# A change to a kernel

A Trainium2 kernel in raw Bass. Each change is traced through the code before it is run; then its result is given, and at the end why.

## The inputs

From the reference program:

~~~python
kernel_name = 'mk_adj_preln_d1_adj_r2_0f634a'
_drawn_inputs = setup_inputs
def setup_inputs(seed: int=0):
    np.random.seed(seed)
    _w = jnp.asarray
    def _rec_inputs():
        import jax
        import jax.numpy as jnp
        _gk = jax.random.key(seed)
        x = -0.0005207 + 1.001 * jax.random.normal(jax.random.fold_in(_gk, 1), (4096, 128), jnp.float32)
        _w = (1.0 + jnp.arange(4096, dtype=jnp.float32)) ** (-0.5)
        _w = _w / _w.mean()
        _pij = jnp.clip(0.000488281 * _w[:, None] * _w[None, :], 0.0, 1.0)
        _a = jax.random.uniform(jax.random.fold_in(_gk, 2), (4096, 4096)) < _pij
        adj = _a.astype(jnp.int32)
        return (x, adj)
    x, adj = _rec_inputs()
    def _L0_gnn_setup():
        import jax, jax.numpy as jnp
        import numpy as np
        MIN_NORM = 1e-15
        EPS = 1e-07
        MASK_FILL = -9000000000000000.0
        def logmap0(x, c):
            K = 1.0 / c
            sqrtK = K ** 0.5
            y = x[:, 1:]
            y_norm = jnp.clip(jnp.linalg.norm(y, axis=-1, keepdims=True), MIN_NORM)
            theta = jnp.clip(x[:, :1] / sqrtK, 1.0 + EPS)
            res = sqrtK * jnp.arccosh(theta) * y / y_norm
            return jnp.concatenate([jnp.zeros_like(x[:, :1]), res], axis=1)
        def proj(x, c):
            K = 1.0 / c
            y = x[:, 1:]
            x0 = jnp.sqrt(K + jnp.sum(y * y, axis=-1, keepdims=True))
            return jnp.concatenate([x0, y], axis=1)
        def expmap0(u, c):
            K = 1.0 / c
            sqrtK = K ** 0.5
            x = u[:, 1:]
            x_norm = jnp.clip(jnp.linalg.norm(x, axis=-1, keepdims=True), MIN_NORM)
            theta = x_norm / sqrtK
            res = jnp.concatenate([sqrtK * jnp.cosh(theta), sqrtK * jnp.sinh(theta) * x / x_norm], axis=1)
            return proj(res, c)
        key = jax.random.key(seed)
        k1, k2, k3, k4, k5 = jax.random.split(key, 5)
        N, D_in, D_out = (4096, 128, 128)
        x = jax.random.normal(k1, (N, D_in), dtype=jnp.float32)
        adj = jax.random.randint(k2, (N, N), 0, 2, dtype=jnp.int32)
        W_gcn = jax.random.normal(k3, (D_in - 1, D_out - 1), dtype=jnp.float32)
        std_w = 1.414 * (2.0 / (D_out + D_out)) ** 0.5
        W_att = jax.random.normal(k4, (D_out, D_out), dtype=jnp.float32) * std_w
        std_a = 1.414 * (2.0 / (2 * D_out + 1)) ** 0.5
        a_att = jax.random.normal(k5, (2 * D_out, 1), dtype=jnp.float32) * std_a
        return {'x': x, 'adj': adj, 'k': 1, 'W_gcn': W_gcn, 'W_att': W_att, 'a_att': a_att}
    _L0_gnn_all = _L0_gnn_setup()
    _L0_gnn_in = {k: v for k, v in _L0_gnn_all.items() if k in ('W_gcn', 'W_att', 'a_att')}
    del _L0_gnn_all
    return {'x': x, 'adj': adj, 'L0_gnn_W_gcn': _L0_gnn_in['W_gcn'], 'L0_gnn_W_att': _L0_gnn_in['W_att'], 'L0_gnn_a_att': _L0_gnn_in['a_att']}
def setup_inputs(seed=0):
    import zlib
    import numpy as np
    out = dict(_drawn_inputs(seed))
    spreads = {}
    factors = {}
    for name, (base, spread) in spreads.items():
        noise = np.random.default_rng([zlib.crc32(name.encode()), seed]).standard_normal(out[name].shape)
        drawn = base * np.exp(spread * noise) if base else spread * noise
        out[name] = jnp.asarray(drawn.astype(out[name].dtype))
    for name, factor in factors.items():
        out[name] = (out[name] * factor).astype(out[name].dtype)
    return out
~~~

## The kernel

This version passes the check below. Parts that the changes do not touch are left out, as marked.

~~~python
import concourse.bass as bass
from concourse import mybir
from contextlib import ExitStack
P = 128
N = 4096
F = 128
TILES = N // P
SLOT = 4096
SLOTS = 8
RING = 4
WIDE, NARROW = 8, 4
WIDES, NARROWS = 3, 2
GROUPS = WIDES + NARROWS
CHUNKS = TILES * N // SLOT
BANK = 512
BT = BANK // F
QUARTERS = 4
QT = TILES // QUARTERS
EPS = 2.0 ** -23
ROOT_EPS = (EPS * (EPS + 2.0)) ** 0.5
G_SCALE = 512.0
class Chain:
    def __init__(self, eng, sem):
        self.eng, self.sem, self.base, self.n = eng, sem, 0, 0
    def __call__(self, ins):
        self.n += 1
        ins.then_inc(self.sem, 1)
        self.eng.wait_ge(self.sem, self.base + self.n)
    def enter(self, it, per):
        self.before, self.per = self.n, per
        self.base, self.n = it * per + self.before, 0
    def leave(self, trips):
        assert self.n == self.per, self.n
        self.base, self.n = 0, self.before + trips * self.per
def layer(nc, x, adj, wg, wgT, wa, waT, a, out):
    f32, i32, bf16, f16 = mybir.dt.float32, mybir.dt.int32, mybir.dt.bfloat16, mybir.dt.float16
    ALU, ACT, AX = mybir.AluOpType, mybir.ActivationFunctionType, mybir.AxisListType
    ctx = ExitStack()
    with ctx:
        def sb(name, shape, dt=f32):
            return ctx.enter_context(nc.sbuf_tensor("sb_" + name, shape, dt))
        def sem(name):
            return ctx.enter_context(nc.semaphore(name))
        raw = sb("raw", [P, SLOTS, SLOT], i32)
        mask = sb("mask", [P, RING, SLOT], bf16)
# ... lines 46 to 83 stand in the diff
        zr = sb("zr", [1, WIDE * P], bf16)
        rden = col("rden", WIDE)
        s1, s2, erw, ey = col("s1", WIDE), col("s2", WIDE), col("erw", 2 * WIDE), col("ey", 2 * WIDE)
        eth, etm, ez, ew, elw, ef = (col(n, WIDE) for n in ("eth", "etm", "ez", "ew", "elw", "ef"))
        exn, eep, een, esh, ech = (col(n, WIDE) for n in ("exn", "eep", "een", "esh", "ech"))
        bank = [ctx.enter_context(nc.psum_tensor(f"bank{b}", [P, 512], f32)) for b in range(8)]
        acc = bank[0:2]
        E = [bank[b][:, :].rearrange("p (t f) -> p t f", f=F) for b in (2, 3)]
        junk = [bank[b][:, :].rearrange("p (t f) -> p t f", f=F) for b in (4, 5)]
# ... lines 93 to 116 stand in the diff
        erw_ready, ey_ready, ez_ready = sem("erw_ready"), sem("ey_ready"), sem("ez_ready")
        elw_ready, ef_ready, eexp_ready, o_ready = sem("elw_ready"), sem("ef_ready"), sem("eexp_ready"), sem("o_ready")
        o_stored = sem("o_stored")
        dve_step, act_step = sem("dve_step"), sem("act_step")
        def quarter(k):
            return slice(k * QT, (k + 1) * QT)
        block = ctx.enter_context(nc.Block())
        @block.sync
        def _(sp):
            for k in range(QUARTERS):
                sp.dma_start(xs[:, quarter(k), :], x[:, quarter(k), :]).then_inc(x_in[k], 16)
                if k == 0:
                    sp.wait_ge(v_copied, 1)
                    sp.dma_start(wge[1:P, 1:F], wg).then_inc(w_in, 16)
            def load(n, s):
                sp.dma_start(raw[:, s, :], adj[n]).then_inc(adj_in[s], 16)
            def store(grp, t0, nt):
                sp.wait_ge(o_ready, grp + 1)
# ... lines 135 to 142 stand in the diff
                load(SLOTS + s, s)
            with sp.Fori(1, WIDES) as g:
                for s in range(SLOTS):
                    sp.wait_ge(masks_ready, g * SLOTS + s + 1)
                    load(g * SLOTS + SLOTS + s, s)
                store(g - 1, (g - 1) * WIDE, WIDE)
            store(WIDES - 1, (WIDES - 1) * WIDE, WIDE)
            for n in range(NARROWS):
                store(WIDES + n, WIDES * WIDE + n * NARROW, NARROW)
# ... lines 152 to 165 stand in the diff
                for b in range(2):
                    r = slice(k * QT + b * BT, k * QT + (b + 1) * BT)
# ... lines 168 to 208 stand in the diff
            act.activation(lw2[:, :], w2[:, :], ACT.Ln).then_inc(ln_done, 1)
            act.wait_ge(d_ready, 1)
            act.activation(pp[:, :], dd[:, :], ACT.Exp, bias=negD[:, :]).then_inc(p_ready, 1)
# ... lines 212 to 218 stand in the diff
                    cols = slice(n * BANK, (n + 1) * BANK)
                    act.activation(numT[:, cols], acc[b][:, :], ACT.Copy)
                    last = act.activation(zr[:, cols], acc[b][0:1, :], ACT.Relu, bias=1.0, scale=-1e34)
                last.then_inc(num_ready, 1)
                act.wait_ge(mn_ready, grp + 1)
                act.activation(mn[:, 0:nt, :], mn[:, 0:nt, :], ACT.Exp).then_inc(ex_ready, 1)
                act.wait_ge(em_ready, grp + 1)
                for t in range(nt):
                    last = act.activation(junk[t // BT][:, t % BT, 1:F], hp[:, t, 1:F], ACT.Square,
                                          accum_out=s1[:, t:t + 1])
                last.then_inc(s1_ready, 1)
                act.wait_ge(erw_ready, grp + 1)
                act.activation(ey[:, 0:2 * nt], erw[:, 0:2 * nt], ACT.Sqrt)
                act.activation(eth[:, 0:nt], erw[:, 0:nt], ACT.Sqrt, bias=1.0).then_inc(ey_ready, 1)
                act.wait_ge(ez_ready, grp + 1)
                act.activation(elw[:, 0:nt], ez[:, 0:nt], ACT.Ln, bias=1.0).then_inc(elw_ready, 1)
                act.wait_ge(ef_ready, grp + 1)
                for t in range(nt):
                    last = act.activation(hp[:, t, 1:F], hp[:, t, 1:F], ACT.Sigmoid, scale=ef[:, t:t + 1])
                step(last)
                for t in range(nt):
                    last = act.activation(junk[t // BT][:, t % BT, 1:F], hp[:, t, 1:F], ACT.Square,
                                          accum_out=s2[:, t:t + 1])
                step(last)
                step(act.activation(exn[:, 0:nt], s2[:, 0:nt], ACT.Sqrt))
                act.activation(eep[:, 0:nt], exn[:, 0:nt], ACT.Exp)
                act.activation(een[:, 0:nt], exn[:, 0:nt], ACT.Exp, scale=-1.0).then_inc(eexp_ready, 1)
            with act.Fori(0, WIDES) as g:
                step.enter(g, 3)
                finish(g, WIDE, (0, 1), (g + 1) * SLOTS)
                step.leave(WIDES)
            for n in range(NARROWS):
                finish(WIDES + n, NARROW, (n,), CHUNKS - (NARROWS - 1 - n) * (CHUNKS - WIDES * SLOTS) // NARROWS)
# ... lines 252 to 314 stand in the diff
            dve.sem_inc(root_arg, 1)
            step(dve.tensor_scalar(t1[:, :], n2[:, :], 1.0 / 42.0, 1.0, ALU.mult, ALU.add))
# ... lines 317 to 323 stand in the diff
            dve.wait_ge(exps_done, 1)
            step(dve.tensor_tensor(t2[:, :], ep[:, :], en[:, :], ALU.subtract))
            step(dve.tensor_scalar(t2[:, :], t2[:, :], 0.5, None, ALU.mult))
            step(dve.scalar_tensor_tensor(t2[:, :], n2[:, :], 0.25, t2[:, :], ALU.is_ge, ALU.mult))
            step(dve.tensor_tensor(sh[:, :], t1[:, :], t2[:, :], ALU.add))
            step(dve.tensor_scalar(sh[:, :], sh[:, :], ROOT_EPS, None, ALU.max))
# ... lines 330 to 336 stand in the diff
            step(dve.tensor_tensor(z[:, :], sh[:, :], t2[:, :], ALU.add))
            step(dve.tensor_scalar(t1[:, :], z[:, :], 1.0, None, ALU.add))
            dve.tensor_scalar(w[:, :], t1[:, :], 2.0 ** 60, None, ALU.min)
            step(dve.tensor_scalar(w2[:, :], t1[:, :], 2.0 ** -60, 1.0, ALU.mult, ALU.max))
            dve.sem_inc(ln_arg, 1)
            log1p_factor(z[:, :], t2[:, :])
            step(dve.tensor_tensor(t2[:, :], t2[:, :], coef[:, :], ALU.mult))
            dve.wait_ge(ln_done, 2)
# ... lines 345 to 360 stand in the diff
            dve.wait_ge(p_ready, 1)
            step(dve.tensor_scalar(pw2[:, :].bitcast(i32), pp[:, :].bitcast(i32), 0x7F800000, None,
                                   ALU.bitwise_and))
            step(dve.tensor_scalar(qq[:, :].bitcast(i32), pp[:, :].bitcast(i32), 0x007FFFFF, 0x3F800000,
# ... lines 365 to 389 stand in the diff
                w = nt * P
                for n in range(tiles):
                    cols = slice(n * w, (n + 1) * w)
                    j = chunk * tiles + n
                    last = dve.tensor_scalar(mask[:, s % RING, cols], raw[:, s, cols], 0.0, pw2[:, j:j + 1],
                                             ALU.is_gt, ALU.mult)
                last.then_inc(masks_ready, 1)
            def divide(grp, nt):
                dve.wait_ge(e_ready, grp + 1)
                for n in range(nt // BT):
                    last = dve.reciprocal(rden[:, n * BT:(n + 1) * BT], E[n][:, :, 0])
                step(last)
                dve.wait_ge(o_stored, grp * 16 + 16)
                for n in range(nt // BT):
                    r = slice(n * BT, (n + 1) * BT)
                    last = dve.tensor_tensor(hp[:, r, :], E[n], rden[:, r].unsqueeze(2).to_broadcast([P, BT, F]),
                                             ALU.mult)
                step(last)
                dve.tensor_scalar(mn[:, 0:nt, :], hp[:, 0:nt, :], 0.0, None, ALU.min).then_inc(mn_ready, 1)
            def elu(grp, nt):
                dve.wait_ge(ex_ready, grp + 1)
                dve.scalar_tensor_tensor(hp[:, 0:nt, :], mn[:, 0:nt, :], -1.0, hp[:, 0:nt, :], ALU.add,
                                         ALU.max).then_inc(em_ready, 1)
            def root_args(grp, nt):
                dve.wait_ge(s1_ready, grp + 1)
                step(dve.tensor_scalar(erw[:, 0:nt], s1[:, 0:nt], ROOT_EPS ** 2, None, ALU.max))
                dve.tensor_scalar(erw[:, nt:2 * nt], s1[:, 0:nt], 1e-30, None, ALU.max).then_inc(erw_ready, 1)
            def log_arg(grp, nt):
                dve.wait_ge(ey_ready, grp + 1)
                step(dve.tensor_scalar(etm[:, 0:nt], eth[:, 0:nt], 1.0, None, ALU.add))
                step(dve.reciprocal(etm[:, 0:nt], etm[:, 0:nt]))
                step(dve.tensor_tensor(etm[:, 0:nt], erw[:, 0:nt], etm[:, 0:nt], ALU.mult))
                dve.tensor_tensor(ez[:, 0:nt], ey[:, 0:nt], etm[:, 0:nt], ALU.add).then_inc(ez_ready, 1)
            def log_scale(grp, nt):
                dve.wait_ge(ez_ready, grp + 1)
                log1p_factor(ez[:, 0:nt], ew[:, 0:nt])
                step(dve.reciprocal(etm[:, 0:nt], ey[:, nt:2 * nt]))
                step(dve.tensor_tensor(ew[:, 0:nt], ew[:, 0:nt], etm[:, 0:nt], ALU.mult))
                dve.wait_ge(elw_ready, grp + 1)
                dve.tensor_tensor(ef[:, 0:nt], ew[:, 0:nt], elw[:, 0:nt], ALU.mult).then_inc(ef_ready, 1)
            def output(grp, nt, t0):
                dve.wait_ge(eexp_ready, grp + 1)
                step(dve.tensor_scalar(exn[:, 0:nt], exn[:, 0:nt], 1e-15, None, ALU.max))
                dve.reciprocal(exn[:, 0:nt], exn[:, 0:nt])
                dve.tensor_tensor(ech[:, 0:nt], eep[:, 0:nt], een[:, 0:nt], ALU.add)
                step(dve.tensor_tensor(esh[:, 0:nt], eep[:, 0:nt], een[:, 0:nt], ALU.subtract))
                step(dve.scalar_tensor_tensor(esh[:, 0:nt], esh[:, 0:nt], 0.5, exn[:, 0:nt], ALU.mult, ALU.mult))
                for t in range(nt):
                    dve.scalar_tensor_tensor(hp[:, t, 1:F], hp[:, t, 1:F], esh[:, t:t + 1],
# ... lines 439 to 462 stand in the diff
                g = WIDES + n
                nt, t0 = (WIDE, (WIDES - 1) * WIDE) if n == 0 else (NARROW, (g - 1 - WIDES) * NARROW + WIDES * WIDE)
                for c in range(chunks):
                    masks(WIDES, n * chunks + c, c, NARROW, SLOT // (NARROW * P))
                    if c == 0:
                        divide(g - 1, nt)
                        elu(g - 1, nt)
                    elif c == 1:
                        root_args(g - 1, nt)
                        log_arg(g - 1, nt)
                        log_scale(g - 1, nt)
                    elif c == 2:
                        output(g - 1, nt, t0)
            g = GROUPS - 1
            divide(g, NARROW)
            elu(g, NARROW)
            root_args(g, NARROW)
            log_arg(g, NARROW)
            log_scale(g, NARROW)
            output(g, NARROW, TILES - NARROW)
        @block.tensor
# ... lines 484 to 531 stand in the diff
                        for i, b in enumerate(banks):
                            at = n * nt * P + i * BANK
                            last = pe.matmul(acc[b][:, :], g[:, j, :], mask[:, s % RING, at:at + BANK],
                                             start=(j == 0 and part == 0), stop=(j == TILES - 1 and part == 1))
                last.then_inc(masks_used, 1)
            def attend(grp, nt):
                pe.wait_ge(num_ready, grp + 1)
                for t in range(nt):
                    e = E[t // BT][:, t % BT, :]
                    rows = slice(t * P, (t + 1) * P)
                    pe.matmul(e, numT[:, rows], wae[:, :], start=True, stop=False)
# ... lines 543 to 556 stand in the diff
                for c in range(chunks):
                    gather(WIDES, n * chunks + c, c, NARROW, SLOT // (NARROW * P), (n,))
            attend(GROUPS - 1, NARROW)
STEPS = 14
def kernel(**inputs):
    import numpy as np
    import concourse.bacc as bacc
    from concourse.bass_utils import run_bass_kernel_spmd
    f = np.ascontiguousarray
    adj = np.asarray(inputs["adj"]).reshape(P, TILES, P, TILES)
    chunks, done = [], 0
    for nt in [WIDE] * WIDES + [NARROW] * NARROWS:
        tiles = SLOT // (nt * P)
        group = adj[:, done:done + nt].reshape(P, nt, P, TILES // tiles, tiles)
        chunks.append(group.transpose(3, 2, 4, 1, 0).reshape(-1, P, SLOT))
# ... lines 572 to 574 left out
    arrays = {
        "x": f(inputs["x"]).reshape(P, TILES, F),
        "adj": f(adj),
        "wg": f(wg), "wgT": f(wg.T), "wa": f(wa), "waT": f(wa.T),
        "a": f(np.asarray(inputs["L0_gnn_a_att"]).reshape(2, F).T),
# ... lines 580 to 583 left out
    out = nc.dram_tensor("out", (P, TILES * F), mybir.dt.float32, kind="ExternalOutput").ap()
    layer(nc, *args, out)
    r = run_bass_kernel_spmd(nc, [arrays], core_ids=[0])
    return r.results[0]["out"].reshape(N, F)
~~~

## The check

Each version is built for the chip and then run in the instruction-level simulator with its race detector on. The run must end, and the outputs must be finite and agree with the reference within bounds. A version can fail by a data race, a semaphore race, a deadlock, NaN or inf, wrong values, a read of memory that it has not written, or a refusal by the build. The simulator fills memory that was never written with NaN and refuses most reads of bytes that still belong to an earlier tile. The race detector takes semaphore waits and drains, with what follows from them, as order. Queue order serves between TensorE's matmuls and transposes, except in the row-tile case below; on another engine it does not order a compute instruction's write after an earlier compute instruction's read, whatever the distance. It also counts as data races, when nothing orders them, two engines on one PSUM bank and 32-partition quadrant, reads included; two matmuls from different row tiles of one tiling mode into one bank and quadrant; and two Pool instructions in which different Q7 cores both read or both write the same 16 partitions, the cores being counted from each operand's start partition. A wait on an engine's compute instruction covers its earlier compute instructions. Most reads of SBUF or PSUM bytes last written under another tensor's name are refused, padding included.

## Change 1, to the kernel above

~~~diff
--- before.py
+++ after.py
@@ -46,38 +46,41 @@
         xs = sb("xs", [P, TILES, F])
         ghi = sb("ghi", [P, TILES, F], f16)
         glo = sb("glo", [P, TILES, F], f16)
-        u = raw[:, SLOTS - 2, :].bitcast(f32).rearrange("p (t f) -> p t f", f=F)
-        pw = raw[:, SLOTS - 1, :].bitcast(f32).rearrange("p (t f) -> p t f", f=F)
         half = RING // 2
-        tmp, uT = (mask[:, h * half:(h + 1) * half, :].rearrange("p a w -> p (a w)").bitcast(f32).rearrange(
+        u, pw = (mask[:, h * half:(h + 1) * half, :].rearrange("p a w -> p (a w)").bitcast(f32).rearrange(
             "p (t f) -> p t f", f=F) for h in range(2))
+        tmp = raw[:, SLOTS - 1, :].bitcast(f32).rearrange("p (t f) -> p t f", f=F)
+        nat = ghi[:, :, :].rearrange("p (b s t) f -> p b s t f", b=2, s=2)
+        uT = glo[:, :, :].rearrange("p (b s t) f -> p b s t f", b=2, s=2)
         hp = sb("hp", [P, WIDE, F])
         mn = sb("mn", [P, WIDE, F])
         numT = mn[:, :, :].rearrange("p t f -> p (t f)")
-        ident, wge, wgeT, waTs = (hp[:, n, :] for n in range(4))
+        wge, wgeT, waTs, idf = (hp[:, n, :] for n in range(4))
+        ident = hp[:, 4, 0:F // 2].bitcast(f16)
+        wrest = hp[:, 5, :]
+        stats = hp[:, 6:8, :].rearrange("p t f -> p (t f)")[:, 0:6 * TILES].rearrange("p (t s) -> p t s", s=6)
+        wparts = sb("wparts", [P, 3, F], bf16)
         spare = numT
         ones = sb("ones", [3, P])
         wae = sb("wae", [P, F])
         a2 = sb("a2", [P, 2])
         v2 = sb("v2", [P, 2])
-        ws = sb("ws", [P, 1])
         def short(n):
             return spare[:, n * TILES:(n + 1) * TILES]
         def col(name, n=TILES, dt=f32):
             return sb(name, [P, n], dt)
-        mean, var, usum, psum2, u0 = (short(n) for n in range(5))
-        rr = col("rr", 2 * TILES)
-        y = col("y", 2 * TILES)
+        mean, var, usum, psum2, rstd = (short(n) for n in range(5))
+        rr = spare[:, 26 * TILES:28 * TILES]
+        y = spare[:, 28 * TILES:30 * TILES]
         tm, z, w, lw, lw2, w2, n2, ep, en, sh, coef = (short(n) for n in range(5, 16))
-        nn, rn, t1, t2 = col("nn"), col("rn"), col("t1"), col("t2")
-        sd = col("sd", 2 * TILES)
-        ss, dd = sd[:, 0:TILES], sd[:, TILES:]
-        kap, pp, pw2, qq, gs = col("kap"), col("pp"), col("pw2"), col("qq"), col("gs")
+        nn, rn, t1, t2, kap, dd, pp, qq, iq, gs = (short(n) for n in range(16, 26))
+        pw2 = col("pw2")
         ext = col("ext", 3)
         extT = sb("extT", [3, 1])
         exd = sb("exd", [3, 3])
         exb = col("exb", 3)
         negD = col("negD", 1)
+        hr = sb("hr", [1, F])
         hs = col("hs", 1)
         R = sb("R", [1, 3, F], bf16)
         rf = sb("rf", [1, F])
@@ -93,24 +96,27 @@
         pT = bank[0:4]
         pP = bank[4:6]
         misc = bank[6]
-        pV, pW, pS = misc[:, 0:2], misc[:, 2:4], misc[:, 32:64]
+        pV, pW = misc[:, 0:2], misc[:, 2:4]
         pE, pB = bank[7][0:3, 0:P], bank[7][:, 256:259]
-        pH, pR = bank[4][:, 0:1], bank[5][0:1, 0:F]
+        pH, pC, pR = bank[6][0:1, 128:128 + F], bank[7][:, 384:385], bank[6][0:1, 384:384 + F]
         adj_in = [sem(f"adj_in{s}") for s in range(SLOTS)]
         x_in = [sem(f"x_in{k}") for k in range(QUARTERS)]
         w_in = sem("w_in")
         zeroed, id_ready = sem("zeroed"), sem("id_ready")
-        centred, squared, var_taken, u_ready = sem("centred"), sem("squared"), sem("var_taken"), sem("u_ready")
+        rstd_arg, rstd_ready, normed, u_ready = sem("rstd_arg"), sem("rstd_ready"), sem("normed"), sem("u_ready")
+        hi_made, nat_ready = sem("hi_made"), sem("nat_ready")
         u_squared, u_taken, uT_made, uT_ready = sem("u_squared"), sem("u_taken"), sem("uT_made"), sem("uT_ready")
         v_made, v_copied, w_made, w_copied = sem("v_made"), sem("v_copied"), sem("w_made"), sem("w_copied")
-        p_made, p_copied, p_squared = sem("p_made"), sem("p_copied"), sem("p_squared")
+        split = sem("split")
+        p_made, p_squared = sem("p_made"), sem("p_squared")
         root_arg, root_done = sem("root_arg"), sem("root_done")
         ln_arg, ln_done, exps_done = sem("ln_arg"), sem("ln_done"), sem("exps_done")
-        kap_ready, ext_ready, extT_made = sem("kap_ready"), sem("ext_ready"), sem("extT_made")
+        ext_ready, extT_made = sem("ext_ready"), sem("extT_made")
         exd_ready, exb_made, d_ready, p_ready = sem("exd_ready"), sem("exb_made"), sem("d_ready"), sem("p_ready")
-        h_summed, hs_ready, r_made, r_ready = sem("h_summed"), sem("hs_ready"), sem("r_made"), sem("r_ready")
+        h_summed, hr_ready, hs_made = sem("h_summed"), sem("hr_ready"), sem("hs_made")
+        hs_ready, r_made, r_ready = sem("hs_ready"), sem("r_made"), sem("r_ready")
         g_ready, hi_ready, lo_ready = sem("g_ready"), sem("hi_ready"), sem("lo_ready")
-        prep_done = sem("prep_done")
+        tmp_free = sem("tmp_free")
         masks_ready, masks_used = sem("masks_ready"), sem("masks_used")
         num_ready, e_ready = sem("num_ready"), sem("e_ready")
         mn_ready, ex_ready, em_ready, s1_ready = sem("mn_ready"), sem("ex_ready"), sem("em_ready"), sem("s1_ready")
@@ -135,8 +141,8 @@
                 sp.dma_start(out[:, bass.ds(t0 * F, nt * F)],
                              hp[:, 0:nt, :].rearrange("p t f -> p (t f)")).then_inc(o_stored, 16)
             for s in range(SLOTS):
-                if s == SLOTS - 2:
-                    sp.wait_ge(prep_done, 1)
+                if s == SLOTS - 1:
+                    sp.wait_ge(tmp_free, 1)
                 load(s, s)
             for s in range(SLOTS):
                 sp.wait_ge(masks_ready, s + 1)
@@ -152,14 +158,40 @@
             sp.wait_ge(o_stored, 16 * (GROUPS + 1))
         @block.gpsimd
         def _(pool):
-            pool.memset(ident[:, :], 0.0).then_inc(zeroed, 1)
+            pool.memset(idf, 0.0).then_inc(zeroed, 1)
             pool.wait_ge(zeroed, 1)
-            pool.affine_select(out=ident[:, :], in_=ident[:, :], compare_op=ALU.not_equal, fill=1.0, base=0,
-                               pattern=[[-1, P]], channel_multiplier=1).then_inc(id_ready, 1)
+            pool.affine_select(out=idf, in_=idf, compare_op=ALU.not_equal, fill=1.0, base=0,
+                               pattern=[[-1, P]], channel_multiplier=1).then_inc(zeroed, 1)
             pool.memset(ones[:, :], 1.0).then_inc(id_ready, 1)
+            pool.wait_ge(zeroed, 2)
+            pool.tensor_copy(ident, idf).then_inc(id_ready, 1)
+            pool.wait_ge(w_copied, 1)
+            pool.wait_ge(w_in, 5 * 16)
+            pool.tensor_copy(wparts[:, 0, :], wge).then_inc(split, 1)
+            pool.wait_ge(split, 1)
+            pool.tensor_tensor(wrest, wge, wparts[:, 0, :], ALU.subtract).then_inc(split, 1)
+            pool.wait_ge(split, 2)
+            pool.tensor_copy(wparts[:, 1, :], wrest).then_inc(split, 1)
+            pool.wait_ge(split, 3)
+            pool.tensor_tensor(wrest, wrest, wparts[:, 1, :], ALU.subtract).then_inc(split, 1)
+            pool.wait_ge(split, 4)
+            pool.tensor_copy(wparts[:, 2, :], wrest).then_inc(split, 1)
         @block.scalar
         def _(act):
             step = Chain(act, act_step)
+            def relu(k):
+                act.wait_ge(normed, k + 1)
+                act.activation(u[:, quarter(k), :], u[:, quarter(k), :], ACT.Relu).then_inc(u_ready, 1)
+            def square(k):
+                act.wait_ge(u_ready, k + 1)
+                act.activation(tmp[:, quarter(k), :], u[:, quarter(k), :], ACT.Square).then_inc(u_squared, 1)
+            def keep_transposes(k):
+                act.wait_ge(uT_made, k + 1)
+                if k >= 2:
+                    act.wait_ge(p_made, k - 1)
+                for part in range(2):
+                    act.activation(uT[:, k % 2, part, :, :].rearrange("p t f -> p (t f)"),
+                                   pT[k % 2 * 2 + part][:, :].bitcast(f16), ACT.Copy).then_inc(uT_ready, 1)
             def keep_products(k):
                 act.wait_ge(p_made, k + 1)
                 act.wait_ge(u_taken, k + 1)
@@ -168,41 +200,39 @@
                     act.activation(pw[:, r, :].rearrange("p t f -> p (t f)"), pP[b][:, :], ACT.Copy)
                     act.activation(tmp[:, r, :].rearrange("p t f -> p (t f)"), pP[b][:, :],
                                    ACT.Square).then_inc(p_squared, 1)
-            act.dma_start(waTs[:, :], waT).then_inc(w_in, 16)
+            act.dma_start(waTs, waT).then_inc(w_in, 16)
             act.dma_start(a2[:, :], a).then_inc(w_in, 16)
             act.wait_ge(v_copied, 1)
             act.dma_start(wgeT[1:P, 1:F], wgT).then_inc(w_in, 16)
             act.dma_start(wae[1:P, 1:F], wa[1:P, 1:F]).then_inc(w_in, 16)
-            for k in range(QUARTERS):
-                q = quarter(k)
-                act.wait_ge(centred, k + 1)
-                act.activation(tmp[:, q, :], u[:, q, :], ACT.Square).then_inc(squared, 1)
-                act.wait_ge(squared, k + 1)
-                act.activation(u[:, q, :], u[:, q, :], ACT.Relu).then_inc(u_ready, 1)
-            for k in range(QUARTERS):
-                q = quarter(k)
-                act.wait_ge(var_taken, k + 1)
-                act.wait_ge(u_ready, k + 1)
-                act.activation(tmp[:, q, :], u[:, q, :], ACT.Square).then_inc(u_squared, 1)
-                act.wait_ge(uT_made, k + 1)
-                for b in range(2):
-                    act.activation(uT[:, k * QT + b * BT:k * QT + (b + 1) * BT, :].rearrange("p t f -> p (t f)"),
-                                   pT[k % 2 * 2 + b][:, :], ACT.Copy).then_inc(uT_ready, 1)
-                if k >= 1:
-                    keep_products(k - 1)
-            keep_products(QUARTERS - 1)
+            act.wait_ge(rstd_arg, 1)
+            act.activation(rstd[:, :], rstd[:, :], ACT.Sqrt).then_inc(rstd_ready, 1)
+            relu(0)
+            relu(1)
+            square(0)
+            keep_transposes(0)
+            relu(2)
+            square(1)
+            keep_transposes(1)
+            relu(3)
+            keep_products(0)
+            square(2)
+            keep_transposes(2)
+            keep_products(1)
+            square(3)
+            keep_transposes(3)
             act.wait_ge(root_arg, 1)
             act.activation(y[:, :], rr[:, :], ACT.Sqrt).then_inc(root_done, 1)
-            act.wait_ge(root_arg, 2)
-            act.activation(y[:, 0:TILES], rr[:, 0:TILES], ACT.Sqrt).then_inc(root_done, 1)
+            keep_products(2)
             act.wait_ge(ln_arg, 1)
             act.activation(lw[:, :], z[:, :], ACT.Ln, bias=1.0).then_inc(ln_done, 1)
-            act.wait_ge(root_arg, 3)
+            keep_products(3)
+            act.wait_ge(root_arg, 2)
             act.activation(nn[:, :], n2[:, :], ACT.Sqrt).then_inc(root_done, 1)
-            act.wait_ge(root_done, 3)
+            act.wait_ge(root_done, 2)
             act.activation(ep[:, :], nn[:, :], ACT.Exp)
             act.activation(en[:, :], nn[:, :], ACT.Exp, scale=-1.0).then_inc(exps_done, 1)
-            act.wait_ge(root_arg, 4)
+            act.wait_ge(root_arg, 3)
             act.activation(y[:, 0:TILES], rr[:, 0:TILES], ACT.Sqrt, scale=2.0 ** -12).then_inc(root_done, 1)
             act.wait_ge(ln_arg, 2)
             act.activation(lw[:, :], w[:, :], ACT.Ln)
@@ -212,7 +242,7 @@
             for k in range(QUARTERS):
                 q = quarter(k)
                 act.wait_ge(g_ready, k + 1)
-                act.activation(ghi[:, q, :], tmp[:, q, :], ACT.Copy).then_inc(hi_ready, 1)
+                act.activation(ghi[:, q, :], pw[:, q, :], ACT.Copy).then_inc(hi_ready, 1)
             def finish(grp, nt, banks, chunks):
                 act.wait_ge(masks_used, RING + chunks)
                 for n, b in enumerate(banks):
@@ -252,63 +282,86 @@
         @block.vector
         def _(dve):
             step = Chain(dve, dve_step)
-            dve.memset(wge[:, :], 0.0)
-            dve.memset(wgeT[:, :], 0.0)
+            dve.memset(wge, 0.0)
+            dve.memset(wgeT, 0.0)
             step(dve.memset(wae[:, :], 0.0))
             dve.memset(wae[0:1, 0:1], 1.0).then_inc(v_copied, 1)
             dve.memset(zr[:, :], 0.0).then_inc(masks_used, RING)
             dve.memset(rden[:, :], 0.0).then_inc(o_stored, 16)
             for k in range(QUARTERS):
-                q = quarter(k)
                 dve.wait_ge(x_in[k], 16)
-                step(dve.tensor_reduce(mean[:, q], xs[:, q, :], AX.X, ALU.add))
-                step(dve.tensor_scalar(mean[:, q], mean[:, q], 1.0 / F, None, ALU.mult))
-                dve.tensor_tensor(u[:, q, :], xs[:, q, :], mean[:, q].unsqueeze(2).to_broadcast([P, QT, F]),
-                                  ALU.subtract).then_inc(centred, 1)
-                if k == 0:
+                for n in range(QT):
+                    last = dve.bn_stats(stats[:, k * QT + n, :], xs[:, k * QT + n, :])
+                step(last)
+                if k == 1:
                     dve.wait_ge(v_made, 1)
                     dve.tensor_copy(v2[:, :], pV).then_inc(v_copied, 1)
-                elif k == 1:
-                    dve.wait_ge(w_made, 1)
-                    dve.tensor_copy(wge[:, 0:1], pW[:, 1:2]).then_inc(w_copied, 1)
-                    dve.tensor_copy(ws[:, :], pW[:, 0:1]).then_inc(w_copied, 1)
-            for k in range(QUARTERS):
-                q = quarter(k)
-                dve.wait_ge(squared, k + 1)
-                dve.tensor_reduce(var[:, q], tmp[:, q, :], AX.X, ALU.add).then_inc(var_taken, 1)
-            for k in range(QUARTERS):
-                q = quarter(k)
+            dve.wait_ge(w_made, 1)
+            dve.tensor_copy(wge[:, 0:1], pW[:, 1:2]).then_inc(w_copied, 1)
+            dve.tensor_tensor(mean[:, :], stats[:, :, 1], stats[:, :, 4], ALU.add)
+            dve.tensor_tensor(t2[:, :], stats[:, :, 2], stats[:, :, 5], ALU.add)
+            step(dve.tensor_tensor(t1[:, :], stats[:, :, 1], stats[:, :, 4], ALU.subtract))
+            step(dve.tensor_tensor(t1[:, :], t1[:, :], t1[:, :], ALU.mult))
+            step(dve.scalar_tensor_tensor(t1[:, :], t1[:, :], F / 4.0, t2[:, :], ALU.mult, ALU.add))
+            step(dve.tensor_scalar(var[:, :], t1[:, :], 1.0 / F, 1e-5, ALU.mult, ALU.add))
+            dve.reciprocal(rstd[:, :], var[:, :]).then_inc(rstd_arg, 1)
+            step(dve.tensor_scalar(mean[:, :], mean[:, :], 0.5, None, ALU.mult))
+            dve.wait_ge(rstd_ready, 1)
+            def norm(k):
+                for n in range(QT):
+                    t = k * QT + n
+                    last = dve.tensor_scalar(u[:, t, :], xs[:, t, :], mean[:, t:t + 1], rstd[:, t:t + 1],
+                                             ALU.subtract, ALU.mult)
+                last.then_inc(normed, 1)
+            def parts(k):
+                q, b = quarter(k), k % 2
+                dve.wait_ge(u_ready, k + 1)
+                if k >= 2:
+                    dve.wait_ge(uT_made, k - 1)
+                dve.tensor_copy(nat[:, b, 0, :, :], u[:, q, :]).then_inc(hi_made, 1)
+                dve.wait_ge(hi_made, k + 1)
+                dve.tensor_tensor(nat[:, b, 1, :, :], u[:, q, :], nat[:, b, 0, :, :],
+                                  ALU.subtract).then_inc(nat_ready, 1)
+            def u_norm(k):
                 dve.wait_ge(u_squared, k + 1)
-                dve.tensor_reduce(usum[:, q], tmp[:, q, 1:F], AX.X, ALU.add).then_inc(u_taken, 1)
-                dve.wait_ge(u_ready, k + 1)
-                step(dve.tensor_copy(u0[:, q], u[:, q, 0]))
-            step(dve.tensor_scalar(var[:, :], var[:, :], 1.0 / F, 1e-5, ALU.mult, ALU.add))
-            step(dve.reciprocal(rr[:, 0:TILES], var[:, :]))
-            step(dve.tensor_tensor(rr[:, TILES:], usum[:, :], rr[:, 0:TILES], ALU.mult))
-            step(dve.tensor_scalar(rr[:, TILES:], rr[:, TILES:], 1e-30, None, ALU.max))
+                dve.tensor_reduce(usum[:, quarter(k)], tmp[:, quarter(k), 1:F], AX.X, ALU.add).then_inc(u_taken, 1)
+            def p_norm(k):
+                dve.wait_ge(p_squared, 2 * k + 2)
+                step(dve.tensor_reduce(psum2[:, quarter(k)], tmp[:, quarter(k), 1:F], AX.X, ALU.add))
+            norm(0)
+            norm(1)
+            parts(0)
+            norm(2)
+            parts(1)
+            norm(3)
+            u_norm(0)
+            parts(2)
+            u_norm(1)
+            parts(3)
+            u_norm(2)
+            step(dve.tensor_scalar(tm[:, :], u[:, :, 0], -1.0, EPS, ALU.add, ALU.max))
+            dve.scalar_tensor_tensor(rr[:, 0:TILES], tm[:, :], 2.0, tm[:, :], ALU.add, ALU.mult)
+            u_norm(3)
+            dve.wait_ge(u_taken, QUARTERS)
+            step(dve.tensor_scalar(rr[:, TILES:], usum[:, :], 1e-30, None, ALU.max))
             dve.sem_inc(root_arg, 1)
+            p_norm(0)
             dve.wait_ge(root_done, 1)
-            step(dve.tensor_tensor(tm[:, :], u0[:, :], y[:, 0:TILES], ALU.mult))
-            step(dve.tensor_scalar(tm[:, :], tm[:, :], -1.0, EPS, ALU.add, ALU.max))
-            dve.reciprocal(t1[:, :], y[:, TILES:])
-            step(dve.scalar_tensor_tensor(rr[:, 0:TILES], tm[:, :], 2.0, tm[:, :], ALU.add, ALU.mult))
-            step(dve.tensor_tensor(coef[:, :], y[:, 0:TILES], t1[:, :], ALU.mult))
-            dve.sem_inc(root_arg, 1)
-            dve.wait_ge(root_done, 2)
             step(dve.tensor_tensor(z[:, :], tm[:, :], y[:, 0:TILES], ALU.add))
+            dve.sem_inc(ln_arg, 1)
+            p_norm(1)
+            step(dve.reciprocal(coef[:, :], y[:, TILES:]))
             def log1p_factor(z_, w_):
                 step(dve.tensor_scalar(w_, z_, 1.0, -1.0, ALU.add, ALU.add))
                 step(dve.reciprocal(w_, w_))
                 step(dve.tensor_tensor(w_, z_, w_, ALU.mult))
-            dve.sem_inc(ln_arg, 1)
-            for k in range(QUARTERS):
-                q = quarter(k)
-                dve.wait_ge(p_squared, 2 * k + 2)
-                step(dve.tensor_reduce(psum2[:, q], tmp[:, q, 1:F], AX.X, ALU.add))
             log1p_factor(z[:, :], w[:, :])
             step(dve.tensor_tensor(coef[:, :], coef[:, :], w[:, :], ALU.mult))
             dve.wait_ge(ln_done, 1)
             step(dve.tensor_tensor(coef[:, :], coef[:, :], lw[:, :], ALU.mult))
+            p_norm(2)
+            p_norm(3)
+            dve.sem_inc(tmp_free, 1)
             step(dve.tensor_tensor(n2[:, :], coef[:, :], coef[:, :], ALU.mult))
             step(dve.tensor_tensor(n2[:, :], n2[:, :], psum2[:, :], ALU.mult))
             step(dve.tensor_scalar(n2[:, :], n2[:, :], 1e-30, None, ALU.max))
@@ -317,7 +370,7 @@
             step(dve.scalar_tensor_tensor(t1[:, :], t1[:, :], 1.0 / 20.0, n2[:, :], ALU.mult, ALU.mult))
             step(dve.scalar_tensor_tensor(t1[:, :], t1[:, :], 1.0, n2[:, :], ALU.add, ALU.mult))
             step(dve.tensor_scalar(t1[:, :], t1[:, :], 1.0 / 6.0, 1.0, ALU.mult, ALU.add))
-            dve.wait_ge(root_done, 3)
+            dve.wait_ge(root_done, 2)
             dve.reciprocal(rn[:, :], nn[:, :])
             step(dve.tensor_tensor(t1[:, :], t1[:, :], nn[:, :], ALU.mult))
             step(dve.scalar_tensor_tensor(t1[:, :], n2[:, :], 0.25, t1[:, :], ALU.is_lt, ALU.mult))
@@ -330,7 +383,7 @@
             step(dve.tensor_tensor(t1[:, :], sh[:, :], sh[:, :], ALU.mult))
             step(dve.tensor_scalar(rr[:, 0:TILES], t1[:, :], 1.0, None, ALU.add))
             dve.sem_inc(root_arg, 1)
-            dve.wait_ge(root_done, 4)
+            dve.wait_ge(root_done, 3)
             step(dve.tensor_scalar(t2[:, :], y[:, 0:TILES], 64.0, 1.0, ALU.mult, ALU.add))
             step(dve.reciprocal(t2[:, :], t2[:, :]))
             step(dve.tensor_tensor(t2[:, :], t1[:, :], t2[:, :], ALU.mult))
@@ -345,16 +398,14 @@
             step(dve.tensor_tensor(lw[:, :], lw[:, :], lw2[:, :], ALU.add))
             step(dve.tensor_tensor(kap[:, :], lw[:, :], t2[:, :], ALU.mult))
             step(dve.tensor_tensor(kap[:, :], kap[:, :], rn[:, :], ALU.mult))
-            dve.sem_inc(kap_ready, 1)
-            dve.tensor_tensor(dd[:, :], kap[:, :], pw[:, :, 0], ALU.mult)
-            step(dve.tensor_tensor(ss[:, :], kap[:, :], pS, ALU.mult))
+            step(dve.tensor_tensor(dd[:, :], kap[:, :], pw[:, :, 0], ALU.mult))
             dve.tensor_reduce(ext[:, 0:1], dd[:, :], AX.X, ALU.max)
             step(dve.tensor_scalar(t1[:, :], dd[:, :], -1.0, None, ALU.mult))
             dve.tensor_reduce(ext[:, 1:2], t1[:, :], AX.X, ALU.max)
-            dve.tensor_reduce(ext[:, 2:3], sd[:, :], AX.X, ALU.max, apply_absolute_value=True).then_inc(ext_ready, 1)
+            dve.tensor_reduce(ext[:, 2:3], v2[:, :], AX.X, ALU.max, apply_absolute_value=True).then_inc(ext_ready, 1)
             dve.wait_ge(extT_made, 1)
             step(dve.tensor_reduce(extT[:, :], pE, AX.X, ALU.max))
-            dve.tensor_scalar(exd[:, :], ident[0:3, 0:3], extT[:, 0:1], None, ALU.mult).then_inc(exd_ready, 1)
+            dve.tensor_scalar(exd[:, :], idf[0:3, 0:3], extT[:, 0:1], None, ALU.mult).then_inc(exd_ready, 1)
             dve.wait_ge(exb_made, 1)
             dve.tensor_scalar(negD[:, :], pB[:, 0:1], -1.0, None, ALU.mult).then_inc(d_ready, 1)
             dve.tensor_copy(exb[:, :], pB)
@@ -365,25 +416,29 @@
                                    ALU.bitwise_and, ALU.bitwise_or))
             step(dve.tensor_scalar(qq[:, :], qq[:, :], G_SCALE, None, ALU.mult))
             step(dve.tensor_tensor(gs[:, :], qq[:, :], kap[:, :], ALU.mult))
+            dve.reciprocal(iq[:, :], qq[:, :])
             for k in range(QUARTERS):
                 q = quarter(k)
-                step(dve.tensor_tensor(tmp[:, q, :], pw[:, q, :], gs[:, q].unsqueeze(2).to_broadcast([P, QT, F]),
+                step(dve.tensor_tensor(pw[:, q, :], pw[:, q, :], gs[:, q].unsqueeze(2).to_broadcast([P, QT, F]),
                                        ALU.mult))
-                dve.tensor_copy(tmp[:, q, 0], qq[:, q]).then_inc(g_ready, 1)
-            for k in range(QUARTERS):
-                q = quarter(k)
+                dve.tensor_copy(pw[:, q, 0], qq[:, q]).then_inc(g_ready, 1)
+            def low(k):
                 dve.wait_ge(hi_ready, k + 1)
-                dve.tensor_tensor(glo[:, q, :], tmp[:, q, :], ghi[:, q, :], ALU.subtract).then_inc(lo_ready, 1)
-            dve.wait_ge(h_summed, 1)
-            step(dve.tensor_copy(hs[:, :], pH))
-            dve.memset(hs[0:1, :], float(N)).then_inc(hs_ready, 1)
-            dve.wait_ge(r_made, 1)
-            dve.wait_ge(lo_ready, QUARTERS)
-            step(dve.tensor_copy(rf[:, :], pR))
-            for n in range(3):
-                step(dve.tensor_copy(R[:, n, :], rf[:, :]))
-                step(dve.tensor_tensor(rf[:, :], rf[:, :], R[:, n, :], ALU.subtract))
-            dve.sem_inc(prep_done, 1)
+                dve.tensor_tensor(glo[:, quarter(k), :], pw[:, quarter(k), :], ghi[:, quarter(k), :],
+                                  ALU.subtract).then_inc(lo_ready, 1)
+            def row_sum():
+                dve.wait_ge(h_summed, 1)
+                dve.tensor_copy(hr[:, :], pH).then_inc(hr_ready, 1)
+                dve.wait_ge(hs_made, 1)
+                dve.tensor_copy(hs[:, :], pC).then_inc(hs_ready, 1)
+                dve.wait_ge(r_made, 1)
+                step(dve.tensor_copy(rf[:, :], pR))
+                for n in range(3):
+                    last = dve.tensor_copy(R[:, n, :], rf[:, :])
+                    if n < 2:
+                        step(last)
+                        step(dve.tensor_tensor(rf[:, :], rf[:, :], R[:, n, :], ALU.subtract))
+                last.then_inc(r_ready, 1)
             def masks(turn, s, chunk, nt, tiles):
                 dve.wait_ge(adj_in[s], turn * 16 + 16)
                 dve.wait_ge(masks_used, turn * SLOTS + s + 1)
@@ -439,24 +494,31 @@
                                              xs[:, t0 + t, 1:F], ALU.mult, ALU.add)
                 dve.scalar_tensor_tensor(hp[:, 0:nt, 0], ech[:, 0:nt], 0.5,
                                          xs[:, bass.ds(t0, nt), 0], ALU.mult, ALU.add).then_inc(o_ready, 1)
-            def wide(grp, before):
+            def wide(grp):
                 for s in range(SLOTS):
                     masks(grp, s, s, WIDE, SLOT // (WIDE * P))
-                    if before and s == 1:
+                    if s == 2:
                         divide(grp - 1, WIDE)
-                    elif before and s == 2:
+                    elif s == 3:
                         elu(grp - 1, WIDE)
-                    elif before and s == 3:
+                    elif s == 4:
                         root_args(grp - 1, WIDE)
-                    elif before and s == 4:
+                    elif s == 5:
                         log_arg(grp - 1, WIDE)
                         log_scale(grp - 1, WIDE)
-                    elif before and s == 6:
+                    elif s == 7:
                         output(grp - 1, WIDE, (grp - 1) * WIDE)
-            wide(0, False)
+            for s in range(SLOTS):
+                if s < QUARTERS:
+                    low(s)
+                if s == half:
+                    dve.wait_ge(lo_ready, QUARTERS)
+                masks(0, s, s, WIDE, SLOT // (WIDE * P))
+                if s == half:
+                    row_sum()
             with dve.Fori(1, WIDES) as g:
                 step.enter(g - 1, STEPS)
-                wide(g, True)
+                wide(g)
                 step.leave(WIDES - 1)
             chunks = SLOTS // NARROWS
             for n in range(NARROWS):
@@ -484,48 +546,53 @@
         def _(pe):
             pe.wait_ge(id_ready, 2)
             pe.wait_ge(w_in, 5 * 16)
-            pe.matmul(pV, waTs[:, :], a2[:, :], start=True, stop=True).then_inc(v_made, 1)
+            pe.matmul(pV, waTs, a2[:, :], start=True, stop=True).then_inc(v_made, 1)
             pe.wait_ge(v_copied, 2)
-            pe.matmul(pW, wgeT[:, :], v2[:, :], start=True, stop=True).then_inc(w_made, 1)
+            pe.matmul(pW, wgeT, v2[:, :], start=True, stop=True).then_inc(w_made, 1)
             def transposes(k):
-                pe.wait_ge(u_ready, k + 1)
+                pe.wait_ge(nat_ready, k + 1)
                 if k >= 2:
                     pe.wait_ge(uT_ready, 2 * (k - 1))
-                for n in range(QT):
-                    last = pe.transpose(pT[k % 2 * 2 + n // BT][:, n % BT * P:(n % BT + 1) * P],
-                                        u[:, k * QT + n, :], ident[:, :])
+                for part in range(2):
+                    to = pT[k % 2 * 2 + part][:, :].bitcast(f16)
+                    for n in range(QT):
+                        last = pe.transpose(to[:, n * P:(n + 1) * P], nat[:, k % 2, part, n, :], ident)
                 last.then_inc(uT_made, 1)
             def products(k):
                 pe.wait_ge(uT_ready, 2 * k + 2)
                 if k == 0:
-                    pe.wait_ge(w_copied, 2)
+                    pe.wait_ge(split, 5)
                 else:
                     pe.wait_ge(p_squared, 2 * k)
                 for n in range(QT):
-                    t = k * QT + n
-                    pe.matmul(pS[:, t:t + 1], uT[:, t, :], ws[:, :], start=True, stop=True)
-                    last = pe.matmul(pP[n // BT][:, n % BT * F:(n % BT + 1) * F], uT[:, t, :], wge[:, :],
-                                     start=True, stop=True)
+                    to = pP[n // BT][:, n % BT * F:(n % BT + 1) * F]
+                    for i in range(6):
+                        last = pe.matmul(to, uT[:, k % 2, i // 3, n, :], wparts[:, i % 3, :],
+                                         start=(i == 0), stop=(i == 5))
                 last.then_inc(p_made, 1)
             transposes(0)
             for k in range(1, QUARTERS):
                 transposes(k)
                 products(k - 1)
             products(QUARTERS - 1)
-            pe.wait_ge(kap_ready, 1)
-            pe.wait_ge(p_squared, 2 * QUARTERS)
-            for t in range(TILES):
-                last = pe.matmul(pH, pw[:, t, :], kap[:, t:t + 1], start=(t == 0), stop=(t == TILES - 1))
-            last.then_inc(h_summed, 1)
             pe.wait_ge(ext_ready, 1)
-            pe.transpose(pE, ext[:, :], ident[:, :]).then_inc(extT_made, 1)
+            pe.transpose(pE, ext[:, :], idf).then_inc(extT_made, 1)
             pe.wait_ge(exd_ready, 1)
             pe.matmul(pB, ones[:, :], exd[:, :], start=True, stop=True).then_inc(exb_made, 1)
-            pe.wait_ge(hs_ready, 1)
-            pe.matmul(pR, hs[:, :], wae[:, :], start=True, stop=True).then_inc(r_made, 1)
-            pe.wait_ge(prep_done, 1)
-            def gather(turn, s, chunk, nt, tiles, banks):
+            for t in range(TILES):
+                if t % QT == 0:
+                    pe.wait_ge(g_ready, t // QT + 1)
+                last = pe.matmul(pH, iq[:, t:t + 1], pw[:, t, :], start=(t == 0), stop=(t == TILES - 1))
+            last.then_inc(h_summed, 1)
+            def row_sum():
+                pe.wait_ge(hr_ready, 1)
+                pe.matmul(pC, hr[:, :], ones[0:1, 0:1], start=True, stop=True).then_inc(hs_made, 1)
+                pe.wait_ge(hs_ready, 1)
+                pe.matmul(pR, hs[:, :], wae[:, :], start=True, stop=True).then_inc(r_made, 1)
+            def gather(turn, s, chunk, nt, tiles, banks, first=False):
                 pe.wait_ge(masks_ready, turn * SLOTS + s + 1)
+                if first:
+                    pe.wait_ge(lo_ready, min(s, QUARTERS - 1) + 1)
                 for n in range(tiles):
                     j = chunk * tiles + n
                     for part, g in enumerate((ghi, glo)):
@@ -543,14 +610,15 @@
                     for part in range(3):
                         last = pe.matmul(e, zr[0:1, rows], R[0:1, part, :], start=False, stop=(part == 2))
                 last.then_inc(e_ready, 1)
-            def wide(grp, before):
-                if before:
-                    attend(grp - 1, WIDE)
+            for s in range(SLOTS):
+                gather(0, s, s, WIDE, SLOT // (WIDE * P), (0, 1), first=True)
+                if s == half:
+                    row_sum()
+            pe.wait_ge(r_ready, 1)
+            with pe.Fori(1, WIDES) as g:
+                attend(g - 1, WIDE)
                 for s in range(SLOTS):
-                    gather(grp, s, s, WIDE, SLOT // (WIDE * P), (0, 1))
-            wide(0, False)
-            with pe.Fori(1, WIDES) as g:
-                wide(g, True)
+                    gather(g, s, s, WIDE, SLOT // (WIDE * P), (0, 1))
             chunks = SLOTS // NARROWS
             for n in range(NARROWS):
                 attend(WIDES + n - 1, WIDE if n == 0 else NARROW)
~~~

### Trace

1. The diff, hunk by hunk.
 - Views: `u`, `pw` move onto `mask` slots 0-1 and 2-3; `tmp` onto `raw` slot 7. `nat` is a view of `ghi`, `uT` of `glo`. Weights, `idf`, `ident`, `wrest`, `stats` sit in `hp`; statistics move into `spare` columns 0-29 × 32. New `wparts`, `hr`.
 - PSUM: `pH` and `pR` go to bank 6, `pC` to bank 7. New semaphores: `rstd_arg`, `normed`, `hi_made`, `nat_ready`, `split`, `hr_ready`, `hs_made`, `tmp_free` and others; `prep_done`, `kap_ready` go.
 - SP: slot 7 waits on `tmp_free`.
 - Pool: builds the identities and the three bf16 parts of `wge`.
 - ACT: sqrt of `rstd`, relu/square/keep helpers, `ghi` copied from `pw`.
 - DVE: `bn_stats`, `norm`, `parts`, norms, `low(k)`, `row_sum`, and a new first loop over the eight slots.
 - PE: f16 transposes, six matmuls per product tile, `pH` from `iq` and `pw`, `row_sum`, and first-turn gathers that wait on `lo_ready`.

2. View sizes. `spare` has 8·128 = 1024 columns = 32 shorts. The names take shorts 0-4, 5-15, 16-25, and `rr` 26-27, `y` 28-29, with no overlap. `stats` needs 6·32 = 192 of 256 columns. A pair of mask slots is 8192 bf16 = 4096 f32 = 32·128. An f16 view of a bank holds 1024 elements = 8 tiles of 128. All fit.

3. Pool and weights. Is `wge` complete when it is split? Pool waits `w_copied >= 1` (DVE's column 0) and `w_in >= 80`. The five increments come from `waTs`, `a2`, `wgeT`, `wae` on ACT and `wge` on SP. Each Pool step then waits on `split` 1 to 4, and PE waits on 5. `id_ready` reaches 2 through `ones` and `ident`. Every Pool operand starts at partition 0, so cores keep to their own partitions.

4. Statistics. With 64 even and 64 odd elements, the between-group term is d²·64·64/128 = 32d², which is `F / 4.0`. The mean is halved from the sum of the two means. `mean` is stepped before `norm`, and `rstd` returns through `rstd_ready`.

5. Buffering of `nat` and `uT`. `parts(2)` overwrites buffer 0 after `uT_made >= 1`. `keep_transposes(2)` overwrites buffer 0 after `p_made >= 1`. `transposes(2)` rewrites banks 0-1 after `uT_ready >= 2`, which is both copies of quarter 0. `transposes(3)` needs 4, the copies of quarter 1.

6. Does the preparation chain cycle? ACT runs relu0, relu1, square0, keepT0, relu2, square1, keepT1, relu3, keepP0. keepT1 needs `uT_made` 2, hence `parts(1)`, which needs only `u_ready` 2. keepP0 needs `products(0)` (`uT_ready` 2, `split` 5) and `u_taken` 1; DVE's `u_norm(0)` needs `u_squared` 1, already given. DVE's `parts(3)` needs relu3, ahead of keepP0. keepP1 needs `products(1)`, behind `transposes(2)` and `parts(2)`, which precede it. ACT's root wait needs `u_norm(3)`, that is square3, issued before. keepP2 and keepP3 then need PE only. No cycle here.

7. Is `rr[:, 0:TILES]` finished at `dve.sem_inc(root_arg, 1)`? The write is not stepped, but `u_norm(3)` follows it and `dve.wait_ge(u_taken, QUARTERS)` waits on that later DVE instruction, covering the earlier one. It closes. `tmp_free` follows the stepped `p_norm(3)`, so the load of raw slot 7 is ordered too.

8. PSUM. `pH` in bank 6 starts after `pW` was copied (through `split`). DVE reads `pH` after `h_summed`; PE then writes `pC` in bank 7 only after `hr_ready`, which covers the earlier `pB` reads. `pR` waits `hs_ready`. No bank conflict.

9. The scale of `pw`. `g_ready` reaches 4, one per quarter; ACT raises `hi_ready` to 4 independently of DVE's later work. PE's `pH` loop needs `g_ready` 1 to 4, all given. So the first-turn loop is entered with `hi_ready` able to reach 4 and `lo_ready` at 0.

10. DVE's first-turn loop by hand. `half = RING // 2` = 4 // 2 = 2, `QUARTERS` = 4.
 - s=0: `low(0)`: `lo_ready` → 1. `masks(0, 0, 0, ...)` needs `adj_in[0] >= 16` and `masks_used >= 1`; it stands at 4 or more. `mask` slot 0 overwrites `u`, whose readers are finished by steps 5 to 7.
 - s=1: `low(1)`: `lo_ready` → 2. Mask slot 1 is written.
 - s=2: `low(2)`: `lo_ready` → 3. Then `if s == half: dve.wait_ge(lo_ready, QUARTERS)` asks for 4.
 Who raises `lo_ready` to 4? The only increment is in `low`, `ALU.subtract).then_inc(lo_ready, 1)`, on DVE. The fourth call is `low(3)`, at s=3, behind this wait in the same instruction stream. Nothing on ACT, PE, Pool or SP increments it.

11. Could another definition rescue it? `half` is assigned once, in the view section, and the local functions do not rebind it. The loop is a Python `range`, so the calls are emitted in textual order. The lines still left out are host-side code around the arrays and `out`, not engine streams. The wait at value 3 can never pass.

12. The others at that point. PE `gather(0, 0)` and `gather(0, 1)` run with `lo_ready` 1 and 2; `gather(0, 2)` needs `masks_ready >= 3`, which is never reached. ACT's `finish` waits `masks_used >= 12`; SP waits `masks_ready >= 3` for its next reload. All stop behind DVE.

13. A remaining place: `masks(0, 2, ...)` would overwrite `pw` in mask slot 2, and PE's `pH` matmuls read `pw`. DVE's `h_summed` wait is in `row_sum()`, after that write, and `masks_used >= 3` is met by the initial 4. `lo_ready` is DVE's own and orders nothing about PE. That would be an unordered write against a PE read, but the write stands behind the wait of step 10 and is never issued.

14. Weighing. The wait for 4 with only three increments ahead of it is certain on every schedule, and is met before the possible race on `pw`. Steps 2 to 9 showed no earlier fault. The forecast is that DVE stops for ever at `lo_ready >= 4` and the run ends in a deadlock.

Verdict before the run: it deadlocks (chance of passing: 2 in 100).

### Result

The version deadlocked.

~~~text
DeadlockException: Deadlock detected!
simulate(): machine quiescent with 17 timeline(s) still parked — deadlock:
  Core 0: DVE waits for an instruction of its own.
  The program has branches, so an instruction said to be still to come may never run.
  Core 0: DVE is stuck at I-705 (EventSemaphore, just before kernel.py:449): lo_ready (Sem151) is 3 and must be >= 4. DVE I-727 (TensorTensor, kernel.py:427) would add 1, but comes 13 instructions after this wait, on the same 
~~~

## Trying a fix

Step 10 found it: DVE I-705 waits for `lo_ready` 4 at 3, and DVE I-727, 13 instructions later, is `low(3)`. The message is cut after "same". Remaining `low` calls must precede the wait. Step 13's race also needs `h_summed` before the mask write over `pw`.

~~~diff
--- before.py
+++ after.py
@@ -510,8 +510,11 @@
                         output(grp - 1, WIDE, (grp - 1) * WIDE)
             for s in range(SLOTS):
-                if s < QUARTERS:
+                if s < half:
                     low(s)
                 if s == half:
+                    for k in range(half, QUARTERS):
+                        low(k)
                     dve.wait_ge(lo_ready, QUARTERS)
+                    dve.wait_ge(h_summed, 1)
                 masks(0, s, s, WIDE, SLOT // (WIDE * P))
                 if s == half:
~~~

All four increments of `lo_ready` now precede the wait, and each needs only `hi_ready`, which ACT can bring to 4. PE reaches `h_summed` before its first gather, so that wait adds no cycle, and it orders the `pH` reads of `pw` before mask slot 2 is written. `row_sum()` keeps its place after the third masks on both engines. What the deadlock hid remains the risk: the values from the split operands, or a race in the later loops. Chance of passing: 83 in 100.

The patched version passed the check.

The run confirms the reordered calls and the added wait together; neither was tested alone, and the patched version was not run on a chip. The patch cures the deadlock and, by the code, the hidden race too. It moves `low(3)` ahead of `masks` for s=2, and that `masks` call now also waits for `h_summed`. The wait on `h_summed` inside `row_sum()` on DVE is now redundant.

## Why change 1 failed

The deciding rule comes from the code and the message: an engine runs its own stream in order, so a wait whose increment stands later on that stream never ends. A chip would hang too; the Trainium skill's page on debugging hangs names an unsatisfiable semaphore wait as a usual cause. Not run on a chip.

Before the change, one loop made all four subtractions, and the wait for `QUARTERS` came after it. `pw` lay in raw slot 7, whose load stood behind SP's wait on `prep_done`, which DVE raised only after its `h_summed` wait.

The hidden fault has its own rule: a write on one engine after a read on another needs an order that covers the read, such as a wait on a semaphore raised by the read or by a later compute instruction of its engine. In change 1, no wait of DVE before the write of mask slot 2 covers PE's reads of `pw`.

The trace in hindsight. Step 10 decided it, and step 11 excluded another increment. The result settles both.

Step 13 named a second fault, the write of mask slot 2 against PE's reads of `pw`. The failing run never reached it, so no run showed it.

To carry over. When work that raises a semaphore is spread over loop trips on one engine, and that engine also waits on the full count inside the loop, count the increments emitted before the wait, its own trip included, and add those that other engines can make while this one waits. Together they must reach the count.
